# A change to a kernel

A Trainium2 kernel in raw Bass. Each change is traced through the code before it is run; then its result is given, and at the end why.

## The inputs

From the reference program:

~~~python
kernel_name = 'mk_flamingo_gated_d2_seqx_r8_927d6c'
~~~

The reference program's inputs, by name, type and shape:

~~~text
x: float32 [2, 512, 128]
ctx_1024: float32 [2, 154, 128]
g_xattn: float32 [2]
g_ffn: float32 [2]
L0_xattn_Wq: float32 [128, 1024]
L0_xattn_Wk: float32 [128, 1024]
L0_xattn_Wv: float32 [128, 1024]
L0_xattn_Wo: float32 [1024, 128]
L0_xattn_bo: float32 [128]
L0_xattn_q_gamma: float32 [64]
L0_xattn_q_beta: float32 [64]
L0_xattn_k_gamma: float32 [64]
L0_xattn_k_beta: float32 [64]
L0_ffn_w_router: float32 [8, 128]
L0_ffn_w_gate: float32 [256, 128]
L0_ffn_w_down: float32 [8, 128, 256]
L1_xattn_fm_w: float32 [8, 8]
L1_xattn_fm_b: float32 [8]
L1_xattn_fc_w: float32 [128, 256]
L1_xattn_fc_b: float32 [128]
L1_ffn_Wr: float32 [128, 8]
L1_ffn_br: float32 [8]
L1_ffn_W1: float32 [8, 128, 512]
L1_ffn_b1: float32 [8, 512]
L1_ffn_W2: float32 [8, 512, 128]
L1_ffn_b2: float32 [8, 128]
~~~

## The kernel

This version passes the check below. Parts that the changes do not touch are left out, as marked.

~~~python
from contextlib import ExitStack
import numpy as np
import concourse.bass as bass
from concourse import mybir
ALU = mybir.AluOpType
ACT = mybir.ActivationFunctionType
AX = mybir.AxisListType
F32 = mybir.dt.float32
F16 = mybir.dt.float16
BF16 = mybir.dt.bfloat16
U32 = mybir.dt.uint32
P = 128
B, N, D = 2, 512, 128
M = 154
KA, KC, KCP = 128, 26, 32
KW = KA + KCP
TB = N // P
T = B * TB
NH, HD = 16, 64
G = 4
NG = NH // G
GT = B * NG
EPS = 1e-5
# ... lines 24 to 26 left out
FD = 16
NB = (N * B + E1 * (P - 1)) // P
WS = 64.0
ROW = {}
# ... lines 31 to 35 left out
ROWS = _at
def build(nc, x_d, out_d, rows_d, ident_d, tri_d, ctx_d, wq_d, wk_d, wv_d, wo_d, fm_d,
          wgate_d, wdown_d, wrouter_d, fcw_d, wr_d, w1_d, b1_d, w2_d, b2_d):
    with ExitStack() as ctx:
        def sb(name, shape, dt=F32):
            return ctx.enter_context(nc.sbuf_tensor(name, shape, dt))
        def sem(name):
            return ctx.enter_context(nc.semaphore(name))
# ... lines 44 to 57 left out
        wq, wk, wv, wo = (stage[:, 1024 * i:1024 * i + 1024] for i in range(4))
        wkm = stage[:, 4096:5120]
        fm = sb("fm", [P, D])
        def row(name):
            a, b = ROW[name]
            return rows[:, a:b]
        ident16 = sb("ident16", [P, P], F16)
        identb = sb("identb", [P, P], BF16)
        big = sb("big", [P, 5 * 2048 + T * NH * P], F16)
# ... lines 67 to 69 left out
        hmean = sb("hmean", [P, 2, NH])
        co = sb("co", [P, 5, HD])
        coc = sb("coc", [P, 1])
        st = sb("st", [P, T, 6])
# ... lines 74 to 146 left out
        xs_d = nc.dram_tensor("sorted_tokens", (NB * P, D), F32, kind="Internal").ap()
        ys_d = nc.dram_tensor("sorted_outputs", (NB * P, D), F32, kind="Internal").ap()
        ps = ctx.enter_context(nc.psum_tensor("ps", [P, 8, 512], F32))
        dma = {n: sem("ld_" + n) for n in ("x", "rows", "ident", "tri", "ctx", "wq", "wk", "wv",
                                           "wo", "small", "wdown", "wgate", "fcw")}
        dma_e = [sem(f"ld_expert{r}") for r in range(2)]
# ... lines 153 to 183 left out
        s_mT = sem("mask_transposed")
        s_mTe = sem("mask_rows")
        s_b2 = sem("selected_b2")
        s_zr = sem("zeros")
        s_zs = sem("scratch_zeroed")
        s_sl = sem("slots")
        s_be = sem("block_experts")
        s_b1 = sem("block_biases")
        s_sc = sem("tokens_scattered")
        s_xl = [sem(f"blocks_loaded{r}") for r in range(2)]
        s_bt = sem("blocks_transposed")
        s_bh = sem("blocks_hi")
        s_bl = sem("blocks_lo")
        s_ye = sem("block_outputs_out")
        s_ys = sem("block_outputs_stored")
        s_yg = [sem(f"outputs_gathered{r}") for r in range(2)]
        s_wh = sem("expert_weights_hi")
        s_wl = sem("expert_weights_lo")
        s_h1p = sem("hidden1_in_psum")
        s_h1 = sem("hidden1_gelu")
        s_h1h = sem("hidden1_hi")
        s_h1l = sem("hidden1_lo")
        s_y1 = sem("experts1_in_psum")
        s_dve = sem("dve_chain")
        s_act = sem("act_chain")
        s_pool = sem("pool_chain")
        s_cst = sem("constants_cast")
        s_tanh = sem("gates_ready")
        s_wc = sem("weights_centred")
        s_hm = sem("wq_means")
        s_wkp = sem("wk_scaled")
        s_wkm = sem("wk_mapped")
        s_whi = sem("weights_hi")
        s_wlo = sem("weights_lo")
        s_chi = sem("ctx_hi")
        s_clo = sem("ctx_lo")
        s_beta = sem("beta_row")
        s_betaT = sem("beta_transposed")
        s_coc = sem("beta_column")
        s_lv = sem("ln_var")
# ... lines 224 to 226 left out
        s_xhi = sem("ln_hi")
        s_xlo = sem("ln_lo")
        s_proj = sem("projection_in_psum")
        s_sqr = sem("squares")
# ... lines 231 to 245 left out
        def per_layer(name):
            return [sem(f"{name}{k}") for k in range(2)]
# ... lines 248 to 275 left out
        JOBS = (("kv", 0), ("kv", 1), ("q", 0), ("q", 1), ("q", 2), ("q", 3), ("kv", 2), ("kv", 3),
                ("q", 4), ("q", 5), ("q", 6), ("q", 7))
        NJ = len(JOBS)
        KTJOB = (3, 4, 5, 6, 9, 10, 11, 12)
        PROJ = []
        for _n in range(NJ):
# ... lines 282 to 285 left out
            if kind == "kv":
                PROJ.append(("v", i))
        def job_of(what, i):
            return JOBS.index(("q" if what == "q" else "kv", i))
        def pair(n):
            b = 2 * (n % 3)
            return ps[:, b:b + 2, :]
        def pair_of(what, i):
            return pair(PROJ.index((what, i)))
        kT1 = kT[:].bitcast(BF16)
        q_stack = (qs.rearrange("p t h a d -> p t h (a d)"), qs1.rearrange("p t h a d -> p t h (a d)"))
        q_T = (qT[:], qT[:].bitcast(BF16))
        ident_q = (ident16, identb)
        QK = (P, 6 * FD)
        SCALE = (1.0, D ** -0.5)
        KPARTS = ((kT[:, 0], kT[:, 1]), (kT1[:, 0],))
        QM = (P - 1, 6 * FD)
        SK = (P, P)
        VW = (HD + 1, 3 * (FD + 1))
        osums = (osum, osum1)
        def pv_parts(k, b, h, c):
            if k == 0:
                v = vc if c else va
                return ((0, v[:, 0, b, h, :]), (0, v[:, 1, b, h, :]), (1, v[:, 0, b, h, :]))
            v = (vc1 if c else va1)[:, b, h].rearrange("p a d -> p (a d)")
            return ((0, v), (1, v[:, 0:2 * V1]))
        def groups():
            return range(-2, GT + 1)
        def where(g, j):
            return G * g + j, g // NG, G * (g % NG) + j
        MROWS = (1, 2)
# ... lines 317 to 319 left out
        def q_bank(g, half):
            return 4 if g == 0 and half else 5
        def attention_pe(pe, k):
# ... lines 323 to 337 left out
            def scores(g, j):
                i, b, h = where(g, j)
                if j == 0:
                    pe.wait_ge(s_md[k], 16 * MROWS[k] * (g + 1))
                if i >= 2:
                    pe.wait_ge(s_e[k], i - 1)
                n = len(KPARTS[k])
                for q, kk in enumerate(KPARTS[k]):
                    last = pe.matmul(ps[:, 2 + i % 2, :], kk[0:SK[k], b, h, 0:KA], qTk[0:SK[k], g % 3, j, :],
                                     start=(q == 0), stop=(q == n - 1))
                last.then_inc(s_s2[k], 1)
            def scores_c(g):
                if g:
                    pe.wait_ge(s_ec[k], g)
                n = len(KPARTS[k])
                for q, kk in enumerate(KPARTS[k]):
                    for j in range(G):
                        i, b, h = where(g, j)
                        last = pe.matmul(ps[KCP * j:KCP * j + KCP, 4, :], kk[0:SK[k], b, h, KA:KW],
                                         qTk[0:SK[k], g % 3, j, :], start=(q == 0), stop=(q == n - 1),
                                         tile_position=(0, KCP * j))
                last.then_inc(s_s2c[k], 1)
            def stacks_ready(b):
                if k == 0:
                    pe.wait_ge(s_ql, TB * (b + 1))
                    pe.wait_ge(s_kl, NG * (b + 1))
                else:
                    pe.wait_ge(s_qd, 3 * (b + 1))
                    pe.wait_ge(s_qa, 2 * (b + 1))
                    pe.wait_ge(s_qp, b + 1)
# ... lines 368 to 381 left out
            def times_values(g, j):
# ... lines 383 to 387 left out
                if j == 1:
                    pe.wait_ge(s_me[k], min(g + 3, GT))
                for t in range(TB):
                    out = ps[:, 6 + i % 2, t * VW[k]:(t + 1) * VW[k]]
# ... lines 392 to 398 left out
            def maxima_in(g):
                pe.wait_ge(s_ms[k], g + 1)
                if g >= 3:
                    pe.wait_ge(s_pve[k], G * (g - 2))
                for t in range(TB):
                    last = pe.transpose(m_ps[k][:, t * P:t * P + P],
                                        m_1[k][:, g % 2, t, 0:MROWS[k]].rearrange("p a j -> p (a j)"), ident_q[k][:])
                last.then_inc(s_mt[k], 1)
            for it in groups():
                ahead, now, behind = 0 <= it + 1 < GT, 0 <= it < GT, 0 <= it - 1 < GT
                if now:
                    scores(it, 0)
# ... lines 411 to 420 left out
                if now:
                    scores_c(it)
                if behind:
                    times_values(it - 1, 0)
                if ahead:
# ... lines 426 to 428 left out
                if it + 2 < GT:
                    queries_in(it + 2, 0)
                if behind:
                    times_values(it - 1, 1)
                    times_values(it - 1, 2)
                if it + 2 < GT:
                    queries_in(it + 2, 1)
                    scores_for_max(it + 2, 0)
                if behind:
                    times_values(it - 1, 3)
        def queries_out(eng, k, g, half):
            o = ps[:, q_bank(g, half), :].bitcast(BF16 if k else F16)[0:QK[k], :].rearrange("p (u n) -> p u n", u=2)
            dst = q_T[k][0:QK[k], g % 3, 2 * half:2 * half + 2, :]
            eng.wait_ge(s_qt[k], 2 * g + half + 1)
            if half == 0:
                eng.activation(dst, o, ACT.Copy).then_inc(s_qea[k], 1)
            else:
                eng.tensor_copy(dst, o).then_inc(s_qed[k], 1)
        def maxima_to_stacks(sp, k, g):
            sp.wait_ge(s_me[k], g + 1)
            for a in range(MROWS[k]):
                sp.dma_start(q_T[k][QM[k] + a:QM[k] + a + 1, g % 3, :, :],
                             m_T[k][G * a:G * a + G, g % 2, :]).then_inc(s_md[k], 16)
        ORDER = (0, 1, 2, G, 3)
        def e32_free(eng, k, g, j):
            if g:
                eng.wait_ge(s_el[k], (G + 1) * (g - 1) + ORDER.index(j) + 1)
        def attention_act(act, k, beside=None):
            def exps(g, j):
                if k == 0 and g == 0 and j == 0:
                    act.wait_ge(s_kl, GT)
                i = G * g + j
                act.wait_ge(s_s2[k], i + 1)
                e32_free(act, k, g, j)
                act.activation(e32[:, j, :], ps[:, 2 + i % 2, :], ACT.Exp, scale=SCALE[k]).then_inc(s_e[k], 1)
            def exps_c(g):
                act.wait_ge(s_s2c[k], g + 1)
                e32_free(act, k, g, G)
                act.activation(e32[:, G, :], ps[:, 4, :], ACT.Exp, scale=SCALE[k]).then_inc(s_ec[k], 1)
            def values_out(g, j):
                i, b, h = where(g, j)
                act.wait_ge(s_pv[k], i + 1)
                act.activation(osums[k][:, TB * b:TB * b + TB, h, :],
                               ps[:, 6 + i % 2, 0:TB * VW[k]].rearrange("p (t d) -> p t d", t=TB),
                               ACT.Copy).then_inc(s_pve[k], 1)
            for it in groups():
                ahead, now, behind = 0 <= it + 1 < GT, 0 <= it < GT, 0 <= it - 1 < GT
                if now:
                    exps(it, 0)
                    exps(it, 1)
                    act.wait_ge(s_e[k], G * it + 1)
                    if it >= 2:
                        act.wait_ge(s_pv[k], G * (it - 1))
                    act.activation(eh[:, it % 2, 0, :], e32[:, 0, :], ACT.Copy).then_inc(s_eha[k], 1)
                    exps(it, 2)
                    exps_c(it)
                if behind:
                    values_out(it - 1, 0)
                if ahead:
                    act.wait_ge(s_mt[k], it + 2)
                    if it >= 1:
                        act.wait_ge(s_md[k], 16 * MROWS[k] * it)
                    act.activation(m_T[k][0:MROWS[k] * G, (it + 1) % 2, :], m_ps[k], ACT.Copy).then_inc(s_me[k], 1)
                if now:
                    exps(it, 3)
                if it + 2 < GT:
                    queries_out(act, k, it + 2, 0)
                if now and beside:
                    beside(it)
                if behind:
                    values_out(it - 1, 1)
                    values_out(it - 1, 2)
                    values_out(it - 1, 3)
        def attention_pool(pool, k, beside=None):
            for g in range(GT):
# ... lines 504 to 514 left out
        def attention_dve(dve, k, link, beside=None):
            def lo(g):
                for n, j in enumerate(ORDER):
                    if n == 0:
                        dve.wait_ge(s_eha[k], g + 1)
                        if g >= 2:
                            dve.wait_ge(s_pv[k], G * (g - 1))
                    else:
                        dve.wait_ge(s_ehp[k], G * g + n)
                    dve.tensor_tensor(el[:, g % 2, j, :], e32[:, j, :], eh[:, g % 2, j, :], ALU.subtract)\
                       .then_inc(s_el[k], 1)
            def maxima(g, heads):
                for j in heads:
                    i = G * g + j
                    for half in range(2):
                        dve.wait_ge(s_s1[k], 2 * i + half + 1)
                        dve.tensor_reduce(mx[:, g % 2, 2 * half:2 * half + 2, j],
                                          ps[:, half, 0:2 * M].rearrange("p (u m) -> p u m", u=2),
                                          AX.X, ALU.max).then_inc(s_mx[k], 1)
            def maxima_split(g):
                dve.wait_ge(s_mx[k], 2 * G * (g + 1))
                if g >= 2:
                    dve.wait_ge(s_mt[k], g - 1)
                hi = m_1[k][:, g % 2, :, 0, :]
                if k == 0:
                    dve.tensor_copy(hi, mx[:, g % 2]).then_inc(s_ms[k], 1)
                else:
                    link(dve.tensor_copy(hi, mx[:, g % 2]))
                    dve.tensor_tensor(m_1[k][:, g % 2, :, 1, :], mx[:, g % 2], hi, ALU.subtract).then_inc(s_ms[k], 1)
# ... lines 544 to 556 left out
        HCH = (NH * HD // P, NH * FD // P)
        oT = qs_flat[:, 12288:16384].rearrange("p (z l n) -> p z l n", z=2, l=2)
        def project_out_pe(pe, k, weights):
            C = HCH[k]
# ... lines 561 to 583 left out
        def project_out_act(act, k):
            C = HCH[k]
            for t in range(T):
                act.wait_ge(s_ot, T * k + t + 1)
                if t >= 2:
                    act.wait_ge(s_wo, T * k + t - 1)
                act.activation(oT[:, t % 2, 0, 0:C * P], ps[:, 2 * (t % 2):2 * (t % 2) + 2, :]
                               .rearrange("p a b -> p (a b)")[:, 0:C * P], ACT.Copy).then_inc(s_oh, 1)
        def normalised(eng, k, o, r, t):
            C, W = HCH[k], o.shape[3]
            if t >= 2:
                eng.wait_ge(s_ot, T * k + t - 1)
            return eng.tensor_tensor(on[:, t % 2, 0:C * P].rearrange("p (h d) -> p h d", d=W), o[:, t],
                                     r[:, t, :].unsqueeze(2).to_broadcast([P, NH, W]), ALU.mult)
        def project_out_pool(pool, k, o, r, first):
            pool.wait_ge(s_rs, k + 2)
            for t in range(first, T, 2):
                normalised(pool, k, o, r, t).then_inc(s_onp, 1)
        def project_out_dve(dve, k, o, r, midway, first):
            C = HCH[k]
# ... lines 604 to 616 left out
        def ln_pe(pe, k):
            for t in range(T):
                pe.wait_ge(s_xn, T * k + t + 1)
                pe.transpose(ps[:, 6 + t // 4, (t % 4) * P:(t % 4 + 1) * P], xn[:, t, :], ident[:]).then_inc(s_xt, 1)
        def halves(ap):
            return (ap[:, 0:N], ap[:, N:2 * N])
        def ln_act(act, k):
            for u in range(2):
                act.wait_ge(s_xt, T * k + TB * (u + 1))
                if k in (1, 3):
                    act.activation(halves(xnT)[u], ps[:, 6 + u, :], ACT.Copy).then_inc(s_xf, 1)
                if k < 3:
                    act.activation(halves(xh[:, 0, :])[u], ps[:, 6 + u, :], ACT.Copy).then_inc(s_xhi, 1)
        def ln_dve(dve, k):
            for u in range(2):
                dve.wait_ge(s_xhi, 2 * k + u + 1)
                dve.tensor_tensor(halves(xh[:, 1, :])[u], ps[:, 6 + u, :], halves(xh[:, 0, :])[u],
                                  ALU.subtract).then_inc(s_xlo, 1)
        def router_pe(pe, k):
            pe.wait_ge(dma["small"], 5 * 16)
            for t in range(T):
                if t % TB == 0:
                    pe.wait_ge(s_xf, 2 * k + t // TB + 1)
                last = pe.matmul(ps[:, 5, t * 8:t * 8 + 8], xnT[:, t * P:t * P + P], wrt[:, k, :], start=True, stop=True)
            last.then_inc(s_rt, 1)
        DVE_TILES = (3, 5, 7)
        def x0_count(t):
            return sum(u not in DVE_TILES for u in range(t + 1))
        LG, EX, GA, MA, MB, KM, CO, TM = range(8)
        def wide(ap):
            return ap.unsqueeze(2).to_broadcast([P, T, 8])
        def iota():
            return rows[:, ROW["iota"][0]:ROW["iota"][1]].unsqueeze(1).to_broadcast([P, T, 8])
# ... lines 650 to 676 left out
        def gates_act(act, k):
            act.wait_ge(s_gm, k + 1)
            act.activation(gt[:, EX], gt[:, LG], ACT.Exp).then_inc(s_ge, 1)
        block = ctx.enter_context(nc.Block())
        @block.sync
        def _(sp):
            for name, dst, src in (
                ("wk", wk, wk_d), ("rows", rows[:], rows_d.partition_broadcast(P)), ("ctx", ctxT, ctx_d),
                ("ident", ident[:], ident_d), ("x", x[:], x_d.rearrange("(t p) d -> p t d", p=P)), ("wv", wv, wv_d), ("wq", wq, wq_d),
                ("tri", tri, tri_d),
                ("wo", wo.rearrange("p (c d) -> p c d", d=D), wo_d.rearrange("(c p) d -> p c d", p=P)),
# ... lines 688 to 703 left out
            sp.wait_ge(s_qa, 4)
            for e in range(E1):
                if e >= 2:
                    for g in range(3) if e == 2 else (e,):
                        maxima_to_stacks(sp, 1, g)
                    sp.wait_ge(s_wl, 2 * (e - 1))
                sp.dma_start(w1f[:, e % 2, 0, :], w1_d[e]).then_inc(dma_e[e % 2], 16)
                sp.dma_start(w1f[:, e % 2, 1, :].rearrange("p (c d) -> p c d", c=HC1), w2_d[e]).then_inc(dma_e[e % 2], 16)
            sp.wait_ge(s_sc, 16 * T)
            for q in range(2):
                b0, b1 = 8 * q, min(8 * q + 8, NB)
                sp.dma_start(xs_rows[:, b0:b1, :], xs_d[b0 * P:b1 * P].rearrange("(b p) d -> p b d", p=P))\
                  .then_inc(s_xl[q], 16)
            for q in range(4):
                b0, b1 = 4 * q, min(4 * q + 4, NB)
                sp.wait_ge(s_ye, b1)
                sp.dma_start(ys_d[b0 * P:b1 * P].rearrange("(b p) d -> p b d", p=P), ys_rows[:, b0:b1, :])\
                  .then_inc(s_ys, 16)
            for u in range(2):
                sp.wait_ge(s_x, 6 + u)
                sp.dma_start(out_d.rearrange("(t p) d -> p t d", p=P)[:, TB * u:TB * u + TB],
                             x[:, TB * u:TB * u + TB]).then_inc(s_fin, 16)
            sp.wait_ge(s_fin, 32)
        def heads(ap):
            return ap.rearrange("p (h d) -> p h d", d=HD)
        def bc(ap, shape, axis):
            return ap.unsqueeze(axis).to_broadcast(shape)
        @block.vector
        def _(dve):
            links = [0]
            reciprocals = [0]
            def link(ins, to=None):
                if to is not None:
                    reciprocals[0] += 1
                    ins.then_inc(to, 1)
                    dve.wait_ge(to, reciprocals[0])
                    return
                links[0] += 1
                ins.then_inc(s_dve, 1)
                dve.wait_ge(s_dve, links[0])
            def rsqrt_newton(y, v, t):
                link(dve.tensor_tensor(t, y, y, ALU.mult))
                link(dve.scalar_tensor_tensor(out=t, in0=t, scalar=-0.5, in1=v, op0=ALU.mult, op1=ALU.mult))
                return dve.scalar_tensor_tensor(out=y, in0=t, scalar=1.5, in1=y, op0=ALU.add, op1=ALU.mult)
            def residual(k, u):
                dve.wait_ge(s_wo, T * k + TB * (u + 1))
                dve.wait_ge(s_bo, 2 * k + 2)
                xs = x[:, TB * u:TB * u + TB, :]
                dve.scalar_tensor_tensor(out=xs, in0=ps[:, 4 + u, :].rearrange("p (t d) -> p t d", t=TB),
                                         scalar=th[:, k:k + 1], in1=xs, op0=ALU.mult, op1=ALU.add).then_inc(s_x, 1)
                dve.wait_ge(s_x, 2 * k + u + 1)
                statistics_of(range(TB * u, TB * u + TB))
            def statistics_of(tiles, by_tile=False):
                for t in tiles:
                    if by_tile and t not in DVE_TILES:
                        dve.wait_ge(s_x0, x0_count(t))
                    i = dve.bn_stats(st[:, t, :], x[:, t, :])
                link(i)
                for t in tiles:
                    i = dve.bn_aggr(mv[:, t, :], st[:, t, :])
                if tiles[-1] == T - 1:
                    i.then_inc(s_mv, 1)
            def layernorm(k):
                dve.wait_ge(s_mv, k + 1)
                dve.tensor_scalar(lnv[:, 0, :], mv[:, :, 1], 1.0, EPS, ALU.mult, ALU.add).then_inc(s_lv, 1)
                dve.wait_ge(s_ly, k + 1)
                link(rsqrt_newton(lnv[:, 1, :], lnv[:, 0, :], lnv[:, 2, :]))
                for t in range(T):
                    dve.tensor_scalar(xn[:, t, :], x[:, t, :], mv[:, t, 0:1], lnv[:, 1, t:t + 1],
                                      ALU.subtract, ALU.mult).then_inc(s_xn, 1)
            def minus_means(w, i):
                link(dve.tensor_reduce(hmean[:, i, :], heads(w), AX.X, ALU.add, negate=True))
                return dve.tensor_scalar(hmean[:, i, :], hmean[:, i, :], 1.0 / HD, None, ALU.mult)
            def split_lo(w, k):
                dve.tensor_tensor(wsp[:, k, 1, :], w, wsp[:, k, 0, :], ALU.subtract).then_inc(s_wlo, 1)
            dve.wait_ge(dma["wk"], 16)
            link(minus_means(wk, 0))
            dve.tensor_tensor(heads(wk), heads(wk), bc(hmean[:, 0, :], [P, NH, HD], 2), ALU.add).then_inc(s_wc, 1)
            dve.wait_ge(dma["rows"], 16)
            s = HD ** -0.5
            a, c, tmp, beta, beta2 = (co[:, i, :] for i in range(5))
            L = HD - 1
            dve.scalar_tensor_tensor(out=a, in0=row("gk"), scalar=s, in1=row("gq"), op0=ALU.mult, op1=ALU.mult)
# ... lines 787 to 793 left out
            dve.wait_ge(s_whi, 1)
            split_lo(wk, 1)
            dve.wait_ge(s_wc, 1)
            wkc = heads(sq[:, 1, :])
            link(dve.tensor_tensor(wkc, heads(wk), bc(c, [P, NH, HD], 1), ALU.mult))
            link(dve.tensor_reduce(hmean[:, 0, :], wkc, AX.X, ALU.add))
            dve.wait_ge(s_betaT, 1)
            dve.tensor_copy(coc[:], ps[:, 6, 0:1]).then_inc(s_coc, 1)
            dve.wait_ge(s_whi, 2)
            split_lo(wv, 3)
            dve.wait_ge(s_wkm, 1)
            dve.tensor_copy(heads(wkm)[:, :, L], hmean[:, 0, :]).then_inc(s_wkm, 1)
            dve.wait_ge(s_wkm, 2)
            dve.wait_ge(s_whi, 3)
            split_lo(wkm, 2)
            def statistics(n):
                kind, i = JOBS[n]
                dst = ssk[:, 0, i, :] if kind == "kv" else ssq[:, 0, i, :]
                for half in range(2):
                    dve.wait_ge(s_sqr, 2 * n + half + 1)
                    hs = slice(half * NH // 2, (half + 1) * NH // 2)
                    last = dve.tensor_reduce(dst[:, hs], heads(sq[:, n % 2, :])[:, hs, :], AX.X, ALU.add)
                link(last)
                dve.tensor_scalar(dst, dst, 1.0 / HD, EPS, ALU.mult, ALU.add).then_inc(s_ss, 1)
            def normalised(n):
                kind, i = JOBS[n]
                dve.wait_ge(s_ry, n + 1)
                if kind == "kv":
# ... lines 822 to 824 left out
                    for half in range(2):
                        hs = slice(half * NH // 2, (half + 1) * NH // 2)
                        dve.wait_ge(s_proj, 2 * PROJ.index(("km", i)) + half + 1)
                        dve.tensor_tensor(km[:, i % 2, hs, 0, :], heads(pair_of("km", i)[:, half, :]),
                                          bc(ssk[:, 1, i, hs], [P, NH // 2, HD], 2), ALU.mult).then_inc(s_km, 1)
                else:
                    link(rsqrt_newton(ssq[:, 1, i, :], ssq[:, 0, i, :], ssq[:, 2, i, :]))
# ... lines 832 to 834 left out
                    for half in range(2):
                        hs = slice(half * NH // 2, (half + 1) * NH // 2)
                        dve.tensor_tensor(qn[:, i % 2, hs, :], heads(pair_of("q", i)[:, half, :]),
                                          bc(ssq[:, 1, i, hs], [P, NH // 2, HD], 2), ALU.mult).then_inc(s_qn, 1)
            for n in range(NJ + 2):
                if n < NJ:
                    statistics(n)
                if n == 0:
                    dve.wait_ge(dma["wq"], 16)
                    minus_means(wq, 1).then_inc(s_hm, 1)
                if n == 1:
                    ln_dve(dve, 0)
                if 0 <= n - 1 < NJ:
                    normalised(n - 1)
                if n < NJ and JOBS[n][0] == "kv":
                    c = JOBS[n][1]
                    dve.wait_ge(s_vh, c + 1)
                    v = vc if c % 2 else va
                    pv = pair_of("v", c).rearrange("p a (h d) -> p (a h) d", d=HD)
# ... lines 854 to 859 left out
            def batch_reciprocals(b):
                dve.wait_ge(s_pve[0], NH * (b + 1))
                link(dve.reciprocal(rsum[:, TB * b:TB * b + TB], osum[:, TB * b:TB * b + TB, :, HD]), s_rs)
# ... lines 863 to 868 left out
            def hidden_lo(c):
                dve.wait_ge(s_h0, c + 1)
                dve.tensor_tensor(hh0[:, c, 1, :], hs[:, c, :], hh0[:, c, 0, :], ALU.subtract).then_inc(s_l0, 1)
# ... lines 872 to 883 left out
            for t in range(T):
# ... lines 885 to 887 left out
                dve.tensor_tensor(yw[:, t % 2], ps[:, 2 * (t % 2):2 * (t % 2) + 2, :].rearrange("p a (e d) -> p (a e) d", d=D),
                                  bc(gt[:, CO, t, :], [P, E0, D], 2), ALU.mult).then_inc(s_yw, 1)
                if t == 4:
                    dve.wait_ge(s_ka, 5)
# ... lines 892 to 945 left out
            NBL, FIRST, BASE, END = range(4)
            def w8(ap, axis):
                return ap.unsqueeze(axis).to_broadcast([P, 8, 8])
            link(dve.tensor_tensor(e88[:], w8(total, 2), w8(row("k128"), 1), ALU.is_gt))
            link(dve.tensor_reduce(e8[:, NBL], e88[:], AX.X, ALU.add))
            link(dve.tensor_tensor(e88[:], w8(e8[:, NBL], 1), row("before").rearrange("p (a b) -> p a b", a=8), ALU.mult))
# ... lines 952 to 960 left out
            link(dve.tensor_reduce(bexp[:, 0], boh[:], AX.X, ALU.add))
            link(dve.tensor_scalar(bexp[:, 1], bexp[:, 0], float(E1 - 1), None, ALU.min))
            dve.tensor_copy(bexp_i[:], bexp[0:1, 1]).then_inc(s_be, 1)
            link(dve.tensor_tensor(boh[:], row("iota").unsqueeze(1).to_broadcast([P, NB, E1]),
                                   bexp[:, 1].unsqueeze(2).to_broadcast([P, NB, E1]), ALU.is_equal))
            dve.wait_ge(dma["small"], 5 * 16)
            for c in range(HC1):
                last = dve.tensor_tensor(b1w[:, :, c, :], boh[:], b1c[:, :, c].unsqueeze(1).to_broadcast([P, NB, E1]), ALU.mult)
            link(last)
            dve.tensor_reduce(b1s[:].rearrange("p b c -> p (b c)"), b1w.rearrange("p b c e -> p (b c) e"),
                              AX.X, ALU.add).then_inc(s_b1, 1)
            for u in range(2):
                dve.wait_ge(s_mT, T)
                dve.tensor_copy(maskT[:, u * 512:u * 512 + 512], ps[0:E1, 6 + u, :]).then_inc(s_mTe, 1)
            for q in range(4):
                b0, b1 = 4 * q, min(4 * q + 4, NB)
                dve.wait_ge(s_bh, q + 1)
                dve.tensor_tensor(xsT[:, 1, b0 * P:b1 * P], ps[:, 6 + q % 2, 0:(b1 - b0) * P], xsT[:, 0, b0 * P:b1 * P],
                                  ALU.subtract).then_inc(s_bl, 1)
            for b in range(NB + 2):
                if b < NB:
                    dve.wait_ge(s_h1h, b + 1)
                    if b >= 4:
                        dve.wait_ge(s_y1, b - 3)
                    dve.tensor_tensor(hT[:, b % 4, 1, :], h32[:, b % 4, :], hT[:, b % 4, 0, :], ALU.subtract)\
                       .then_inc(s_h1l, 1)
                if b >= 2:
                    dve.wait_ge(s_y1, b - 1)
                    y = ps[:, 2 + b % 2, 0:2 * D].rearrange("p (v n) -> p n v", v=2)
                    dve.tensor_reduce(ys_rows[:, b - 2, :], y, AX.X, ALU.add).then_inc(s_ye, 1)
# ... lines 991 to 1000 left out
        def _(pool):
# ... lines 1002 to 1007 left out
            def cast(dst, src):
                return pool.tensor_scalar(dst, src, 1.0, 0.0, ALU.mult, ALU.add)
            pool.wait_ge(dma["ident"], 16)
            cast(ident16[:], ident[:]).then_inc(s_cst, 1)
            cast(identb[:], ident[:]).then_inc(s_cst, 1)
            pool.wait_ge(s_chi, 1)
            pool.tensor_tensor(c16[:, 1, :], ctxT.rearrange("p a b -> p (a b)"), c16[:, 0, :],
                               ALU.subtract).then_inc(s_clo, 1)
            pool.wait_ge(s_wc, 1)
            pool.wait_ge(s_beta, 1)
            pool.tensor_tensor(heads(wkm), heads(wk), bc(co[:, 0, :], [P, NH, HD], 1), ALU.mult).then_inc(s_wkp, 1)
            pool.wait_ge(s_wkp, 1)
            pool.tensor_tensor(heads(wkm)[:, :, 0:HD - 1], heads(wkm)[:, :, 0:HD - 1],
                               heads(wkm)[:, :, HD - 1:HD].to_broadcast([P, NH, HD - 1]),
                               ALU.subtract).then_inc(s_wkm, 1)
            pool.wait_ge(dma["tri"], 16)
            cast(trib[:], tri).then_inc(s_cst, 1)
            pool.memset(onesb[:], 1.0).then_inc(s_cst, 1)
            pool.wait_ge(s_hm, 1)
            pool.tensor_tensor(heads(wq), heads(wq), bc(hmean[:, 1, :], [P, NH, HD], 2), ALU.add).then_inc(s_wc, 1)
            pool.wait_ge(s_wc, 2)
            pool.wait_ge(s_whi, 4)
            pool.tensor_tensor(wsp[:, 0, 1, :], wq, wsp[:, 0, 0, :], ALU.subtract).then_inc(s_clo, 1)
            pool.memset(km[:, :, :, 1, HD - 1:HD], 0.0).then_inc(s_ones, 1)
            for n in range(NJ + 2):
                if 0 <= n - 1 < NJ and JOBS[n - 1][0] == "kv":
                    c = JOBS[n - 1][1]
                    pool.wait_ge(s_km, 2 * (c + 1))
                    if c == 2:
                        pool.wait_ge(s_kt, NG)
# ... lines 1038 to 1069 left out
            def link(ins):
                links[0] += 1
                ins.then_inc(s_pool, 1)
                pool.wait_ge(s_pool, links[0])
# ... lines 1074 to 1113 left out
            def weights_lo(e):
                pool.wait_ge(s_wh, e + 1)
                for v in range(2):
                    pool.tensor_tensor(w1s[:, e, 1, 512 * v:512 * v + 512], w1f[:, e % 2, v, :],
                                       w1s[:, e, 0, 512 * v:512 * v + 512], ALU.subtract).then_inc(s_wl, 1)
            def parts_summed(g):
                i, b, h = where(g, 0)
                pool.wait_ge(s_pve[1], G * (g + 1))
                o3 = osum1[:, TB * b:TB * b + TB, h:h + G]
                o1 = os1[:, TB * b:TB * b + TB, h:h + G]
                link(pool.tensor_tensor(o1, o3[:, :, :, 0:V1], o3[:, :, :, V1:2 * V1], ALU.add))
                pool.tensor_tensor(o1, o1, o3[:, :, :, 2 * V1:3 * V1], ALU.add).then_inc(s_os, 1)
            def beside(g):
                if g >= 2:
                    parts_summed(g - 2)
                if g < GT - 1:
                    weights_lo(g)
# ... lines 1131 to 1149 left out
        def _(act):
            links = [0]
            def link(ins):
                links[0] += 1
                ins.then_inc(s_act, 1)
                act.wait_ge(s_act, links[0])
            def rsqrt_first(y, v):
                link(act.activation(y, v, ACT.Ln))
                return act.activation(y, y, ACT.Exp, scale=-0.5)
            act.preload_act_table(ACT.Tanh)
            act.wait_ge(dma["rows"], 16)
            act.activation(th[:], rows[:, ROW["gx"][0]:ROW["gf"][1]], ACT.Tanh).then_inc(s_tanh, 1)
            act.preload_act_table_set("natural_log_exp_and_others")
            act.wait_ge(dma["ctx"], 16)
            act.activation(c16[:, 0, :], ctxT.rearrange("p a b -> p (a b)"), ACT.Copy).then_inc(s_chi, 1)
            act.wait_ge(s_wc, 1)
            act.activation(wsp[:, 1, 0, :], wk, ACT.Copy).then_inc(s_whi, 1)
            act.wait_ge(dma["wv"], 16)
            act.activation(wsp[:, 3, 0, :], wv, ACT.Copy).then_inc(s_whi, 1)
            act.wait_ge(s_wkm, 2)
            act.activation(wsp[:, 2, 0, :], wkm, ACT.Copy).then_inc(s_whi, 1)
            for n in range(NJ + 2):
                if n < NJ:
                    kind, i = JOBS[n]
                    what = "k" if kind == "kv" else "q"
                    if n >= 2:
                        act.wait_ge(s_ss, n - 1)
                    for half in range(2):
                        act.wait_ge(s_proj, 2 * PROJ.index((what, i)) + half + 1)
                        act.activation(sq[:, n % 2, half * 512:half * 512 + 512], pair_of(what, i)[:, half, :],
                                       ACT.Square).then_inc(s_sqr, 1)
                if 0 <= n - 1 < NJ:
                    kind, i = JOBS[n - 1]
                    act.wait_ge(s_ss, n)
                    st_ = ssk if kind == "kv" else ssq
                    rsqrt_first(st_[:, 1, i, :], st_[:, 0, i, :]).then_inc(s_ry, 1)
                if n < NJ and JOBS[n][0] == "kv":
                    c = JOBS[n][1]
                    act.wait_ge(s_proj, 2 * (PROJ.index(("v", c)) + 1))
                    v = vc if c % 2 else va
                    pv = pair_of("v", c).rearrange("p a (h d) -> p (a h) d", d=HD)
                    act.activation(v[:, 0, c // 2, :, 0:HD], pv, ACT.Copy).then_inc(s_vh, 1)
                if n == 0:
                    act.wait_ge(s_wc, 2)
                    act.activation(wsp[:, 0, 0, :], wq, ACT.Copy).then_inc(s_whi, 1)
                    act.wait_ge(s_lv, 1)
                    rsqrt_first(lnv[:, 1, :], lnv[:, 0, :]).then_inc(s_ly, 1)
                if n == 1:
                    ln_act(act, 0)
                if 0 <= n - 2 < NJ and JOBS[n - 2][0] == "q":
                    t = JOBS[n - 2][1]
                    act.wait_ge(s_qn, 2 * (t + 1))
                    act.activation(qs[:, t, :, 0, 0:HD - 1], qn[:, t % 2, :, 0:HD - 1], ACT.Copy).then_inc(s_qh, 1)
# ... lines 1203 to 1220 left out
            def layernorm(k):
                act.wait_ge(s_lv, k + 1)
                rsqrt_first(lnv[:, 1, :], lnv[:, 0, :]).then_inc(s_ly, 1)
                ln_act(act, k)
# ... lines 1225 to 1262 left out
            def weights_hi(e):
                act.wait_ge(dma_e[e % 2], 32 * (e // 2 + 1))
                act.activation(w1s[:, e, 0, :], w1f[:, e % 2].rearrange("p v n -> p (v n)"), ACT.Copy).then_inc(s_wh, 1)
# ... lines 1266 to 1270 left out
            def tokens_hi(q):
                b0, b1 = 4 * q, min(4 * q + 4, NB)
                act.wait_ge(s_bt, q + 1)
                act.activation(xsT[:, 0, b0 * P:b1 * P], ps[:, 6 + q % 2, 0:(b1 - b0) * P], ACT.Copy).then_inc(s_bh, 1)
            tokens_hi(0)
            tokens_hi(1)
# ... lines 1277 to 1287 left out
        def _(pe):
            pe.wait_ge(dma["ident"], 16)
            pe.wait_ge(s_beta, 1)
            pe.transpose(ps[:, 6, 0:P], co[:, 3:5, :].rearrange("p a d -> p (a d)"), ident[:]).then_inc(s_betaT, 1)
            def project(n, xs, k):
                for half in range(2):
                    banks_free(n - 3, half)
                    for i, (a, w) in enumerate(((0, 0), (0, 1), (1, 0))):
                        last = pe.matmul(pair(n)[:, half, :], xs[a], wsp[:, k, w, half * 512:half * 512 + 512],
                                         start=(i == 0), stop=(i == 2))
                    last.then_inc(s_proj, 1)
            def keys_transposed(g):
                b, h0 = g // NG, G * (g % NG)
                if g == 0:
                    pe.wait_ge(s_ones, 7)
                    pe.wait_ge(s_xlo, 2)
                else:
                    pe.wait_ge(s_kf, g)
# ... lines 1306 to 1312 left out
            def banks_free(n, half):
                if n < 0:
                    return
                what, i = PROJ[n]
                if what == "k":
                    pe.wait_ge(s_sqr, 2 * job_of(what, i) + half + 1)
                elif what == "km":
                    pe.wait_ge(s_km, 2 * i + half + 1)
                elif what == "v":
                    pe.wait_ge(s_vl, i + 1)
                else:
                    pe.wait_ge(s_qn, 2 * i + half + 1)
            pe.wait_ge(s_chi, 1)
            for n, (what, i) in enumerate(PROJ):
                if n == 0:
                    pe.wait_ge(s_wlo, 1)
                    pe.wait_ge(s_clo, 1)
                if (what, i) == ("km", 0):
                    pe.wait_ge(s_wlo, 3)
                if (what, i) == ("v", 0):
                    pe.wait_ge(s_wlo, 2)
                if (what, i) == ("q", TB):
                    pe.wait_ge(s_xlo, 2)
                if (what, i) == ("q", 0):
                    pe.wait_ge(s_xlo, 1)
                    pe.wait_ge(s_clo, 2)
                if what == "q":
                    project(n, [xh[:, j, i * P:i * P + P] for j in range(2)], 0)
                else:
                    project(n, [c16[:, j, i * P:i * P + P] for j in range(2)], {"k": 1, "km": 2, "v": 3}[what])
                if (what, i) == ("v", 1):
                    pe.wait_ge(s_coc, 1)
                    ln_pe(pe, 0)
                if what in "qv" and job_of(what, i) in KTJOB:
                    keys_transposed(KTJOB.index(job_of(what, i)))
            keys_transposed(GT - 1)
            pe.wait_ge(s_qn, 2 * T)
# ... lines 1350 to 1355 left out
            HILO = ((0, 0), (0, 1), (1, 0))
            ln_pe(pe, 1)
            pe.wait_ge(s_xlo, 4)
            pe.wait_ge(s_wg, 1)
            for c in range(2):
# ... lines 1361 to 1408 left out
            ln_pe(pe, 2)
            pe.wait_ge(s_xlo, 6)
            for t in range(T):
                for i, (a, w) in enumerate(HILO):
# ... lines 1413 to 1427 left out
                                     start=(u == 0), stop=(u == t))
            for u in range(T):
                last = pe.matmul(ps[:, 4, T * 8:T * 8 + 8], onesb[:], maskb[:, u, :], start=(u == 0), stop=(u == T - 1))
            last.then_inc(s_cum, 1)
            for t in range(T):
                pe.transpose(ps[0:E1, 6 + t // 4, (t % 4) * P:(t % 4 + 1) * P], gt[:, MA, t, :], ident[:]).then_inc(s_mT, 1)
            pe.wait_ge(s_be, 1)
            expert = [pe.value_load(bexp_i[0:1, b:b + 1], min_val=0, max_val=E1 - 1) for b in range(NB)]
            def block_in(q):
                pe.wait_ge(s_xl[q // 2], 16)
                if q >= 2:
                    pe.wait_ge(s_bl, q - 1)
                for b in range(4 * q, min(4 * q + 4, NB)):
                    last = pe.transpose(ps[:, 6 + q % 2, (b % 4) * P:(b % 4 + 1) * P], xs_rows[:, b, :], ident[:])
                last.then_inc(s_bt, 1)
            def block_hidden(b):
                if b >= 2:
                    pe.wait_ge(s_h1, HC1 * (b - 1))
                for c in range(HC1):
                    for i, (v, a) in enumerate(HILO):
                        w = w1s[:, bass.ds(expert[b], 1), v, c * P:(c + 1) * P].rearrange("p a n -> p (a n)")
                        last = pe.matmul(ps[:, b % 2, c * P:(c + 1) * P], w, xsT[:, a, b * P:(b + 1) * P],
                                         start=(i == 0), stop=(i == 2))
                last.then_inc(s_h1p, 1)
            def block_output(b):
                pe.wait_ge(s_h1l, b + 1)
                if b >= 2:
                    pe.wait_ge(s_ye, b - 1)
                y = ps[:, 2 + b % 2, 0:2 * D].rearrange("p (v n) -> p v n", v=2)
                for c in range(HC1):
                    w = w1s[:, bass.ds(expert[b], 1), :, 512 + c * P:512 + (c + 1) * P].rearrange("p a v n -> p (a v) n")
                    for a in ((0, 1) if c == 0 else (1, 0)):
                        last = pe.matmul(y[:, 0:2 - a, :], hT[:, b % 4, a, c * P:(c + 1) * P], w[:, 0:2 - a, :],
                                         start=(c == 0 and a == 0), stop=(c == HC1 - 1 and a == 0))
                last.then_inc(s_y1, 1)
# ... lines 1463 to 1481 left out
NAMES = ("rows", "ident", "tri", "ctx", "wq", "wk", "wv", "wo", "fm", "wgate", "wdown", "wrouter",
         "fcw", "wr", "w1", "b1", "w2", "b2")
def laid_out(i):
    f = {k: np.asarray(v) for k, v in i.items()}
    row = np.zeros((1, ROWS), np.float32)
    for name, v in (("bo", f["L0_xattn_bo"]), ("gq", f["L0_xattn_q_gamma"]), ("bq", f["L0_xattn_q_beta"]),
                    ("gk", f["L0_xattn_k_gamma"]), ("bk", f["L0_xattn_k_beta"]), ("gx", f["g_xattn"]),
                    ("gf", f["g_ffn"]), ("fmb", np.tile(f["L1_xattn_fm_b"], NH)), ("fcb", f["L1_xattn_fc_b"]),
# ... lines 1490 to 1500 left out
    return {
        "x": f["x"].reshape(B * N, D), "rows": row, "ident": np.eye(P, dtype=np.float32),
        "tri": np.triu(np.ones((P, P), np.float32)),
        "ctx": np.concatenate(tiles).T.reshape(D, 2 * B, P),
        "wq": f["L0_xattn_Wq"], "wk": f["L0_xattn_Wk"], "wv": f["L0_xattn_Wv"], "wo": f["L0_xattn_Wo"],
        "fm": fm.reshape(P, P), "wgate": f["L0_ffn_w_gate"].T,
        "wdown": f["L0_ffn_w_down"].transpose(2, 0, 1).reshape(2, P, E0 * D).transpose(1, 0, 2),
        "wrouter": f["L0_ffn_w_router"].T, "fcw": f["L1_xattn_fc_w"].T.reshape(2, P, D).transpose(1, 0, 2),
        "wr": f["L1_ffn_Wr"], "w1": f["L1_ffn_W1"], "b1": f["L1_ffn_b1"].reshape(E1, HC1, P).transpose(2, 0, 1),
        "w2": f["L1_ffn_W2"].reshape(E1, HC1, P, D).transpose(0, 2, 1, 3), "b2": f["L1_ffn_b2"],
    }
def kernel(**inputs):
    from concourse import bacc
    from concourse.bass_utils import run_bass_kernel_spmd
    nc = bacc.Bacc("TRN2", target_bir_lowering=False, num_devices=1)
    arrays = {k: np.ascontiguousarray(v) for k, v in laid_out(inputs).items()}
    aps = {k: nc.dram_tensor(k + "_in", v.shape, mybir.dt.from_np(v.dtype), kind="ExternalInput").ap()
           for k, v in arrays.items()}
    out = nc.dram_tensor("out", (B * N, D), F32, kind="ExternalOutput").ap()
    build(nc, aps["x"], out, *[aps[k] for k in NAMES])
    r = run_bass_kernel_spmd(nc, [{k + "_in": v for k, v in arrays.items()}], core_ids=[0])
    return r.results[0]["out"].reshape(B, N, D)
~~~

## The check

Each version is built for the chip and then run in the instruction-level simulator with its race detector on. The run must end, and the outputs must be finite and agree with the reference within bounds. A version can fail by a data race, a semaphore race, a deadlock, NaN or inf, wrong values, a read of memory that it has not written, or a refusal by the build. The simulator fills memory that was never written with NaN and refuses most reads of bytes that still belong to an earlier tile. The race detector takes semaphore waits and drains, with what follows from them, as order. Queue order serves between TensorE's matmuls and transposes, except in the row-tile case below; on another engine it does not order a compute instruction's write after an earlier compute instruction's read, whatever the distance. It also counts as data races, when nothing orders them, two engines on one PSUM bank and 32-partition quadrant, reads included; two matmuls from different row tiles of one tiling mode into one bank and quadrant; and two Pool instructions in which different Q7 cores both read or both write the same 16 partitions, the cores being counted from each operand's start partition. A wait on an engine's compute instruction covers its earlier compute instructions. Most reads of SBUF or PSUM bytes last written under another tensor's name are refused, padding included.

## Change 1, to the kernel above

~~~diff
--- before.py
+++ after.py
@@ -190,7 +190,7 @@
         s_be = sem("block_experts")
         s_b1 = sem("block_biases")
         s_sc = sem("tokens_scattered")
-        s_xl = [sem(f"blocks_loaded{r}") for r in range(2)]
+        s_xl = [sem(f"blocks_loaded{r}") for r in range(4)]
         s_bt = sem("blocks_transposed")
         s_bh = sem("blocks_hi")
         s_bl = sem("blocks_lo")
@@ -210,8 +210,6 @@
         s_cst = sem("constants_cast")
         s_tanh = sem("gates_ready")
         s_wc = sem("weights_centred")
-        s_hm = sem("wq_means")
-        s_wkp = sem("wk_scaled")
         s_wkm = sem("wk_mapped")
         s_whi = sem("weights_hi")
         s_wlo = sem("weights_lo")
@@ -482,13 +480,13 @@
                     act.activation(eh[:, it % 2, 0, :], e32[:, 0, :], ACT.Copy).then_inc(s_eha[k], 1)
                     exps(it, 2)
                     exps_c(it)
-                if behind:
-                    values_out(it - 1, 0)
                 if ahead:
                     act.wait_ge(s_mt[k], it + 2)
                     if it >= 1:
                         act.wait_ge(s_md[k], 16 * MROWS[k] * it)
                     act.activation(m_T[k][0:MROWS[k] * G, (it + 1) % 2, :], m_ps[k], ACT.Copy).then_inc(s_me[k], 1)
+                if behind:
+                    values_out(it - 1, 0)
                 if now:
                     exps(it, 3)
                 if it + 2 < GT:
@@ -710,8 +708,8 @@
                 sp.dma_start(w1f[:, e % 2, 0, :], w1_d[e]).then_inc(dma_e[e % 2], 16)
                 sp.dma_start(w1f[:, e % 2, 1, :].rearrange("p (c d) -> p c d", c=HC1), w2_d[e]).then_inc(dma_e[e % 2], 16)
             sp.wait_ge(s_sc, 16 * T)
-            for q in range(2):
-                b0, b1 = 8 * q, min(8 * q + 8, NB)
+            for q in range(4):
+                b0, b1 = 4 * q, min(4 * q + 4, NB)
                 sp.dma_start(xs_rows[:, b0:b1, :], xs_d[b0 * P:b1 * P].rearrange("(b p) d -> p b d", p=P))\
                   .then_inc(s_xl[q], 16)
             for q in range(4):
@@ -801,9 +799,9 @@
             dve.tensor_copy(coc[:], ps[:, 6, 0:1]).then_inc(s_coc, 1)
             dve.wait_ge(s_whi, 2)
             split_lo(wv, 3)
-            dve.wait_ge(s_wkm, 1)
+            dve.wait_ge(s_wkm, 2)
             dve.tensor_copy(heads(wkm)[:, :, L], hmean[:, 0, :]).then_inc(s_wkm, 1)
-            dve.wait_ge(s_wkm, 2)
+            dve.wait_ge(s_wkm, 3)
             dve.wait_ge(s_whi, 3)
             split_lo(wkm, 2)
             def statistics(n):
@@ -841,7 +839,7 @@
                     statistics(n)
                 if n == 0:
                     dve.wait_ge(dma["wq"], 16)
-                    minus_means(wq, 1).then_inc(s_hm, 1)
+                    minus_means(wq, 1).then_inc(s_wc, 1)
                 if n == 1:
                     ln_dve(dve, 0)
                 if 0 <= n - 1 < NJ:
@@ -972,12 +970,16 @@
             for u in range(2):
                 dve.wait_ge(s_mT, T)
                 dve.tensor_copy(maskT[:, u * 512:u * 512 + 512], ps[0:E1, 6 + u, :]).then_inc(s_mTe, 1)
-            for q in range(4):
+            def tokens_lo(q):
                 b0, b1 = 4 * q, min(4 * q + 4, NB)
                 dve.wait_ge(s_bh, q + 1)
                 dve.tensor_tensor(xsT[:, 1, b0 * P:b1 * P], ps[:, 6 + q % 2, 0:(b1 - b0) * P], xsT[:, 0, b0 * P:b1 * P],
                                   ALU.subtract).then_inc(s_bl, 1)
+            for q in range(3):
+                tokens_lo(q)
             for b in range(NB + 2):
+                if b == 1:
+                    tokens_lo(3)
                 if b < NB:
                     dve.wait_ge(s_h1h, b + 1)
                     if b >= 4:
@@ -1015,17 +1017,17 @@
                                ALU.subtract).then_inc(s_clo, 1)
             pool.wait_ge(s_wc, 1)
             pool.wait_ge(s_beta, 1)
-            pool.tensor_tensor(heads(wkm), heads(wk), bc(co[:, 0, :], [P, NH, HD], 1), ALU.mult).then_inc(s_wkp, 1)
-            pool.wait_ge(s_wkp, 1)
+            pool.tensor_tensor(heads(wkm), heads(wk), bc(co[:, 0, :], [P, NH, HD], 1), ALU.mult).then_inc(s_wkm, 1)
+            pool.wait_ge(s_wkm, 1)
             pool.tensor_tensor(heads(wkm)[:, :, 0:HD - 1], heads(wkm)[:, :, 0:HD - 1],
                                heads(wkm)[:, :, HD - 1:HD].to_broadcast([P, NH, HD - 1]),
                                ALU.subtract).then_inc(s_wkm, 1)
             pool.wait_ge(dma["tri"], 16)
             cast(trib[:], tri).then_inc(s_cst, 1)
             pool.memset(onesb[:], 1.0).then_inc(s_cst, 1)
-            pool.wait_ge(s_hm, 1)
+            pool.wait_ge(s_wc, 2)
             pool.tensor_tensor(heads(wq), heads(wq), bc(hmean[:, 1, :], [P, NH, HD], 2), ALU.add).then_inc(s_wc, 1)
-            pool.wait_ge(s_wc, 2)
+            pool.wait_ge(s_wc, 3)
             pool.wait_ge(s_whi, 4)
             pool.tensor_tensor(wsp[:, 0, 1, :], wq, wsp[:, 0, 0, :], ALU.subtract).then_inc(s_clo, 1)
             pool.memset(km[:, :, :, 1, HD - 1:HD], 0.0).then_inc(s_ones, 1)
@@ -1166,7 +1168,7 @@
             act.activation(wsp[:, 1, 0, :], wk, ACT.Copy).then_inc(s_whi, 1)
             act.wait_ge(dma["wv"], 16)
             act.activation(wsp[:, 3, 0, :], wv, ACT.Copy).then_inc(s_whi, 1)
-            act.wait_ge(s_wkm, 2)
+            act.wait_ge(s_wkm, 3)
             act.activation(wsp[:, 2, 0, :], wkm, ACT.Copy).then_inc(s_whi, 1)
             for n in range(NJ + 2):
                 if n < NJ:
@@ -1190,7 +1192,7 @@
                     pv = pair_of("v", c).rearrange("p a (h d) -> p (a h) d", d=HD)
                     act.activation(v[:, 0, c // 2, :, 0:HD], pv, ACT.Copy).then_inc(s_vh, 1)
                 if n == 0:
-                    act.wait_ge(s_wc, 2)
+                    act.wait_ge(s_wc, 3)
                     act.activation(wsp[:, 0, 0, :], wq, ACT.Copy).then_inc(s_whi, 1)
                     act.wait_ge(s_lv, 1)
                     rsqrt_first(lnv[:, 1, :], lnv[:, 0, :]).then_inc(s_ly, 1)
@@ -1331,11 +1333,11 @@
                     pe.wait_ge(s_wlo, 3)
                 if (what, i) == ("v", 0):
                     pe.wait_ge(s_wlo, 2)
-                if (what, i) == ("q", TB):
-                    pe.wait_ge(s_xlo, 2)
                 if (what, i) == ("q", 0):
                     pe.wait_ge(s_xlo, 1)
                     pe.wait_ge(s_clo, 2)
+                if (what, i) == ("q", TB):
+                    pe.wait_ge(s_xlo, 2)
                 if what == "q":
                     project(n, [xh[:, j, i * P:i * P + P] for j in range(2)], 0)
                 else:
@@ -1434,7 +1436,7 @@
             pe.wait_ge(s_be, 1)
             expert = [pe.value_load(bexp_i[0:1, b:b + 1], min_val=0, max_val=E1 - 1) for b in range(NB)]
             def block_in(q):
-                pe.wait_ge(s_xl[q // 2], 16)
+                pe.wait_ge(s_xl[q], 16)
                 if q >= 2:
                     pe.wait_ge(s_bl, q - 1)
                 for b in range(4 * q, min(4 * q + 4, NB)):
~~~

### Trace

1. The hunks in order.
 - `s_xl`: 2 semaphores become 4.
 - `s_hm` and `s_wkp` are removed.
 - `attention_act`: `values_out(it - 1, 0)` moves behind the `m_T` copy (`s_mt`, `s_md`, `s_me`, `s_pve`, banks 6/7).
 - `sync`: `xs_rows` loads become four of up to 4 blocks.
 - DVE: the `s_wkm` waits become 2 and 3.
 - DVE: `minus_means(wq, 1)` increments `s_wc`.
 - DVE: `tokens_lo(3)` moves to `b == 1` of the block loop (`s_bh`, `s_bl`, bank 7).
 - Pool: `s_wkm` replaces `s_wkp`, and the `s_wc` waits become 2 and 3.
 - ACT: the waits are `s_wkm` 3 and `s_wc` 3.
 - PE: two `if` blocks are swapped.
 - PE: `block_in` waits on `s_xl[q]`.

2. Semaphore count. Two are added and two removed, so the total is that of the passing kernel and stays within the 256 per core that the Trainium skill's overview gives. No printed line still names `s_hm` or `s_wkp`.

3. `s_xl`. NB = (1024 + 8·127)//128 = 15, the 8 coming from the `[P, 8, 8]` forms and `e8`. Loads are q=0: 0..4, q=1: 4..8, q=2: 8..12, q=3: 12..15. `block_in(q)` reads blocks 4q..min(4q+4, 15), exactly the range of load q. Could one DMA's partial increments satisfy another's wait? Each load owns its semaphore, and the Trainium skill's DMA page makes only the full 16 mean landed; each wait is for 16. All loads still follow `sp.wait_ge(s_sc, 16 * T)`. Destinations are disjoint. Closed.

4. `s_wkm`, in time order.
 - Pool mult writes all of `wkm` and raises it to 1.
 - Pool waits 1, subtracts into columns 0..62, and raises it to 2.
 - DVE waits 2, writes column L = 63 from `hmean[:, 0]`, and raises it to 3.
 - DVE waits 3, and ACT waits 3 before `wsp[:, 2, 0, :]`.

 Could DVE overwrite column 63 while Pool still reads it as the broadcast operand? The old wait of 1 was the subtract's only increment; the new wait of 2 is the same event. A wait of 1 can be met only by the mult, because the subtract is issued after it. Closed by `dve.wait_ge(s_wkm, 2)`.

5. `s_wc`.
 - DVE raises it to 1 after centring `wk`, and later has `dve.wait_ge(s_wc, 1)` itself.
 - At n=0 the final `tensor_scalar` into `hmean[:, 1]` raises it to 2.
 - Pool waits 2, adds into `wq`, raises it to 3, and waits 3.
 - ACT waits 3 before copying `wq`.

 Could increment 2 arrive before increment 1 and fool a wait of 1? DVE's own wait of 1 lies between them. Could Pool's add come second? It sits behind its wait of 2. The waits of 1 on Pool and ACT guard `wk` centring, which is increment 1. `minus_means` keeps its internal `link` before the scaling. Deadlock: Pool's wait of 2 names the event that `s_hm` named. Closed.

6. `attention_act` order. The copy at iteration `it` waits `s_mt >= it + 2`, that is `maxima_in(it + 1)`. That waits `s_ms >= it + 2` and, for it ≥ 2, `s_pve >= G*(it - 1)`. Does that need the moved `values_out`? For it=2 the need is 4, meaning the outputs of group 0. ACT has finished `values_out(0, 0..3)` in iteration 1. The moved call raises it from 4 to 5, not needed. For it=6 the need is 20, and iteration 5 finished group 4, giving 20. The last ahead trip is it = GT − 2 = 6. At it=7 and 8 only the output runs. For it=0 nothing is behind.

7. PE side. `times_values(it - 1, 1)` waits `s_me >= min(it + 2, GT)`, which the copy in the same ACT iteration gives. `times_values(it - 1, 0)` is issued before it. The copy no longer waits for that head's values, while `values_out(it - 1, 0)` now stands behind the copy's waits, of which `s_mt` does not need it (step 6). Before the change, `s_me` also covered the read of bank 6 by `values_out(it - 1, 0)`. Does `times_values(it - 1, 2)`, rewriting bank 6 (i=4(it−1)+2), lose cover? Its reuse wait is in left-out lines. Head 3 rewrites bank 7 after `values_out(it - 1, 1)`, which was never covered by any `s_me`, so a wait by index i must exist there, and it is issued for every head unless the hidden lines distinguish heads. This closes as far as the print allows.

8. Other readers of `s_pve` and `s_me`. `parts_summed` waits G*(g+1) and `batch_reciprocals` waits 16(b+1). These are multiples of 4, reached at a group's head 3, whose call did not move. `maxima_to_stacks` waits `s_me >= g + 1`; slot g%3 was read by scores of group g−3, whose exps precede the copy on ACT. `m_T[(it + 1) % 2]` is still guarded by `s_md >= 16 * MROWS * it`. For bank safety, bank 7 of `m_ps`, if that is its place, is released by the same `s_me` wait. The DVE lines of attention are partly left out, yet `exps(it, 3)` stands after the copy in both versions.

9. `tokens_lo`. DVE runs q=0,1,2, then at b=0 waits `s_h1h >= 1`, writes `hT` slot 0, and at b=1 runs `tokens_lo(3)`, which waits `s_bh >= 4`. `block_in(3)` needs only `s_bl >= 2`, which is given. ACT `tokens_hi(3)` needs `s_bt` 4. In the passing version DVE finished q=3 before any `s_h1l`, so `block_in(3)` and `tokens_hi(3)` cannot depend on `s_h1l` or `s_ye`. The wait for `s_bh` 4 at b=1 is therefore met.

10. Can `s_h1h >= 1` depend on `s_bl` 4? `block_hidden(0)` reads `xsT` blocks 0 only, needing `s_bl` 1. The PE wait on `s_bl` before it stands in left-out lines. A wait for all four there would deadlock with the new order; a per-quarter wait would not. The printed `tokens_hi(0)`, `tokens_hi(1)` followed by other lines suggests interleaving by quarters, but this does not prove it. No printed line makes a cycle.

11. Other effects of the move. `ys_rows[:, 0]` is first written at b=2, after `tokens_lo(3)`, so even if it shared bytes with `xs_rows` the order holds: `s_bh` 4 implies all transposes ended. Bank 7 is read by DVE after ACT's `s_bh` 4, and no printed PE write uses it then. Blocks 12..14 need `s_bl` 4, issued early at b=1, far ahead of block 12.

12. PE `if` swap: ("q", 4) and ("q", 0) are exclusive conditions, so no trip changes.

13. Weighing: the semaphore merges are chained event by event, and the split loads match their readers. The riskiest new access is DVE's late write of `xsT` lo blocks 12..14, closed against `block_in(3)` by `pe.wait_ge(s_bl, q - 1)` needing only 2; the residual risk is an unseen `s_bl` wait before `block_hidden(0)`. The forecast is a pass.

Verdict before the run: it passes the check (chance of passing: 80 in 100).

### Result

The version passed the check.

## Why change 1 passed

A near version failed with a data race:

~~~text
RaceCondition: Single-core race (core 0)
READ(big) without proper synchronization with prior op WRITE(big) which is Pool instruction #21, but this READ is only synchronized with Pool instructions through #20.
Prior Instruction I-1480 :  PL TensorTensor wait:S[weights_hi]>=4 out=[dt.float16@big_set+1024:[[26624, 128], [1, 1024]]] in=[dt.float32@stage_set:[[5120, 128], [1, 1024]], dt.float16@big_set:[[26624, 128], [1, 1024]]] op=AluOpType.subtract  update:S[ctx_lo]++1
[cut]
~~~

From that version to this one:

~~~diff
--- before.py
+++ after.py
@@ -1336,7 +1336,7 @@
                 if (what, i) == ("q", 0):
                     pe.wait_ge(s_xlo, 1)
+                    pe.wait_ge(s_clo, 2)
                 if (what, i) == ("q", TB):
                     pe.wait_ge(s_xlo, 2)
-                    pe.wait_ge(s_clo, 2)
                 if what == "q":
                     project(n, [xh[:, j, i * P:i * P + P] for j in range(2)], 0)
~~~

The PE order swap leaves the waits intact. The easiest place to break was the first query projection. `project(n, ..., 0)` for `("q", 0)` multiplies by `wsp[:, 0, 1, :]`, the low half of `wq`, which Pool writes in the subtract that carries the second `s_clo` increment. The block for `("q", 0)` still holds `pe.wait_ge(s_clo, 2)`, so every query projection, 0 included, follows that write. `("q", 0)` and `("q", TB)` cannot both be true, so exchanging the blocks alters no trip.

The near version differs only in having that wait under `("q", TB)`, with TB = 4. Of the two waits, only `s_xlo` 1 then stands before the projection of query tile 0. The message names the write exactly: Pool #21, I-1480, the TensorTensor subtract with `S[weights_hi]>=4` and `S[ctx_lo]++1`. The reader is cut from the message and is likely the first `("q", 0)` matmul with w = 1. "Only synchronized through #20" fits the code: `s_xlo` 1 follows ACT's `ln_act(act, 0)`, which follows `act.wait_ge(s_wc, 3)`, the Pool add into `wq` just before the subtract. The deciding rule comes from the message and the stated check: a cross-engine read must be ordered after its producer's write by semaphore waits or drains, or by what follows from them. The near version's behaviour on a chip was not run.

The trace in hindsight. The forecast was right. Step 12 decided the tested place: the two conditions exclude each other. It never followed `s_clo` to the `wsp[:, 0, 1, :]` write, so the line that matters was not named.

Step 13 is false in "closed against block_in(3) by `pe.wait_ge(s_bl, q - 1)`": `block_in(3)` does not touch `xsT`. With value 2 that wait orders its rewrite of bank 7 after the read in `tokens_lo(1)`. The readers of the late `xsT` blocks are the `block_hidden` matmuls, whose `s_bl` wait is not printed.

Steps 7 and 10 rested on left-out lines; step 8 guessed the bank of `m_ps`. The pass settles, for the checker, that bank 6 reuse is ordered and that no wait for all four `s_bl` precedes the first block.

To carry over. When wait blocks keyed to loop trips are reordered, check for each wait that it still stands at the first trip that reads the producer's bytes, here `s_clo` 2 before `("q", 0)` and not only before `("q", TB)`.
